# A change to a kernel

A Trainium2 kernel in Tile for eight cores. Each change is traced through the code before it is run; then its result is given, and at the end why.

## The inputs

From the reference program:

~~~python
kernel_name = 'mk_hybrid_d1_jaxref_r4_f223ac'
~~~

The reference program's inputs, by name, type and shape, before any split over the cores:

~~~text
L0_attn_a_hidden_states: bfloat16 [4, 512, 512]
L0_attn_a_Wq: bfloat16 [512, 512]
L0_attn_a_bq: bfloat16 [512]
L0_attn_a_Wk: bfloat16 [512, 512]
L0_attn_a_bk: bfloat16 [512]
L0_attn_a_Wv: bfloat16 [512, 512]
L0_attn_a_bv: bfloat16 [512]
L0_attn_a_Wo: bfloat16 [512, 512]
L0_attn_a_bo: bfloat16 [512]
L0_attn_a_truth_gate: bfloat16 [1]
L0_attn_a_balance_gate: bfloat16 [1]
L0_attn_a_order_gate: bfloat16 [1]
L0_attn_a_justice_gate: bfloat16 [1]
L0_attn_a_harmony_gate: bfloat16 [1]
L0_attn_b_in_proj_w: bfloat16 [1024, 512]
L0_attn_b_gate_proj_w: bfloat16 [1024, 512]
L0_attn_b_out_proj_w: bfloat16 [512, 1024]
L0_attn_b_conv_w: bfloat16 [1024, 4]
L0_attn_b_conv_b: bfloat16 [1024]
L0_attn_b_dt_w: bfloat16 [16, 64]
L0_attn_b_dt_b: bfloat16 [16]
L0_attn_b_A_log: bfloat16 [16, 64]
L0_attn_b_Bp: bfloat16 [16, 64]
L0_attn_b_Cp: bfloat16 [16, 64]
L0_attn_b_Dp: bfloat16 [16, 64]
L0_ffn_gate_w: bfloat16 [512, 1536]
L0_ffn_up_w: bfloat16 [512, 1536]
L0_ffn_down_w: bfloat16 [1536, 512]
L0_ffn_gate_scale: bfloat16 [1536]
L0_ffn_up_scale: bfloat16 [1536]
L0_ffn_down_scale: bfloat16 [512]
~~~

## The kernel

This version passes the check below. Lines that stand in the diff are not repeated here, as marked.

~~~python
import numpy as np
import concourse.bass as bass
from concourse import mybir
from concourse.masks import make_identity
BF = mybir.dt.bfloat16
F32 = mybir.dt.float32
U16 = mybir.dt.uint16
AF = mybir.ActivationFunctionType
ALU = mybir.AluOpType
AX = mybir.AxisListType
PAIR = ("core_a", "core_b")
ALL8 = ("core_a", "core_b", "hbm")
A_ = "L0_attn_a_"
B_ = "L0_attn_b_"
F_ = "L0_ffn_"
def input_shard_spec():
    return {
        A_ + "hidden_states": (PAIR, None, None),
        A_ + "Wq": (PAIR, "hbm"),
        A_ + "Wk": (PAIR, "hbm"),
        A_ + "Wv": (PAIR, "hbm"),
        A_ + "Wo": (PAIR, "hbm"),
        B_ + "in_proj_w": (ALL8, None),
        B_ + "gate_proj_w": (ALL8, None),
        B_ + "out_proj_w": (None, ALL8),
        F_ + "gate_w": (PAIR, "hbm"),
        F_ + "up_w": (PAIR, "hbm"),
        F_ + "down_w": (PAIR, "hbm"),
        F_ + "down_scale": ("hbm",),
    }
def kernel(tc, ins, outs):
    nc = tc.nc
    v, s, gp, pe, sy = nc.vector, nc.scalar, nc.gpsimd, nc.tensor, nc.sync
    out = outs[0][:, :, :].flatten_outer_dims()
    x = ins[A_ + "hidden_states"]
    prev = np.zeros((8, 8), np.float32)
    for r in range(1, 8, 2):
        prev[r, r - 1] = 1.0
    prev_t = nc.inline_tensor(prev, name="prev_onehot")
    pid_sy = sy.partition_id()
    pid_pe = pe.partition_id()
# ... lines 42 to 102 stand in the diff
        make_identity(nc, idn[:])
        mhalf = sb.tile([128, 4], F32, name="mhalf")
# ... lines 105 to 112 stand in the diff
        def layernorm(tiles, dsts):
            n = len(tiles)
            st = wk.tile([128, n, 6], F32, name="ln_st")
            ag = wk.tile([128, n, 2], F32, name="ln_ag")
            rs = wk.tile([128, n], F32, name="ln_rs")
            for i, t in enumerate(tiles):
                v.bn_stats(st[:, i, :], t)
                v.bn_aggr(ag[:, i, :], st[:, i, :])
            gp.tensor_scalar(rs[:], ag[:, :, 1], 1e-5, None, op0=ALU.add)
            gp.tensor_tensor(rs[:], rs[:], mhalf[:, 0:n], op=ALU.pow)
# ... lines 123 to 134 stand in the diff
            sem = dict(zip(order, cc.sems))
            def share(nm, src):
                inc = cc.remote_dma_broadcast_einops(
                    cc_tiles[nm][:], src, remote_sem=sem[nm], repeat="R p f -> S p R f"
# ... lines 139 to 159 stand in the diff
                layernorm([xt[2 * tp + i][:] for i in range(2)], [xn[i][:] for i in range(2)])
# ... lines 161 to 177 stand in the diff
            v.tensor_scalar(cst[:, 0:1], sig[:, 0:1], 0.5 * 0.05 / 512, 0.5 * 0.05 / 512, op0=ALU.mult, op1=ALU.add)
            isq = 1.0 / np.sqrt(32.0)
            v.tensor_scalar(
                cst[:, 1:2], sig[:, 1:2], float(-0.05 * isq), float(0.95 * isq), op0=ALU.mult, op1=ALU.add
# ... lines 182 to 226 stand in the diff
                v.tensor_tensor(
                    VA[:, t, :, 0:32],
                    p[:].rearrange("p (h d) -> p h d", d=32),
# ... lines 230 to 281 stand in the diff
                        )
# ... lines 283 to 420 stand in the diff
            dtw = sb.tile([128, 128], BF, name="dtw")
            gp.memset(dtw[:], 0.0)
            gp.tensor_copy(dtw[0:64, 0:127:18], dtwT[0:64, :])
            gp.tensor_copy(dtw[64:128, 1:128:18], dtwT[64:128, :])
            dtb = sb.tile([16, 1], F32, name="dtb")
            gp.tensor_copy(dtb[:], dtb0[:])
# ... lines 427 to 502 stand in the diff
                R = share(f"f{q}", fin[q][:])
                for c in range(2):
                    (sy, s)[c].dma_start(out=ov[q, :, 4 * c : 4 * c + 4, :], in_=R[:, 4 * c : 4 * c + 4, :])
            ffn(x3, write, "b")
            mp_cm.__exit__(None, None, None)
~~~

## The check

Each version is built for the chip and then run in the instruction-level simulator with its race detector on. The run must end, and the outputs must be finite and agree with the reference within bounds. A version can fail by a data race, a semaphore race, a deadlock, NaN or inf, wrong values, a read of memory that it has not written, or a refusal by the build. The simulator fills memory that was never written with NaN and refuses most reads of bytes that still belong to an earlier tile. Tile gives a tile its slot at its first write; tiles of one tag take their slots in the order in which the code first writes them, while other ready work may be reordered; a deadlock over slots is found when the kernel is built.

## Change 1, to the kernel above

~~~diff
--- before.py
+++ after.py
@@ -42,61 +42,69 @@
     h_sy = sy.snap(pid_sy % 2)
     q_off = pe.snap((pid_pe % 2) * 256)
     with tc.sbuf_pool(name="sb", bufs=1) as sb, tc.sbuf_pool(name="wk", bufs=3) as wk, tc.psum_pool(
-        name="ps", bufs=8
+        name="ps", bufs=2
     ) as ps:
         ap_cm = tc.sbuf_pool(name="ap", bufs=1)
         ap = ap_cm.__enter__()
-        def bank(shape, dt=F32):
-            return ps.tile(shape, dt, name="bank", tag="bank")
+        TAGS = {"mm": 2, "s": 2, "st": 3, "po": 1}
+        def bank(shape, dt=F32, tag="mm"):
+            return ps.tile(shape, dt, name="bk_" + tag, tag=tag, bufs=TAGS[tag])
+        qkv = ("k", "q", "v")
+        wraw = {}
+        for n in qkv:
+            wraw[n] = ap.tile([128, 256], BF, name="wraw_" + n)
         xt = [ap.tile([128, 512], BF, name=f"x{t}") for t in range(4)]
-        for t in range(4):
+        s.dma_start(out=wraw["k"][:], in_=ins[A_ + "Wk"][:, :])
+        sy.dma_start(out=xt[0][:], in_=x[0, 0:128, :])
+        s.dma_start(out=wraw["q"][:], in_=ins[A_ + "Wq"][:, :])
+        sy.dma_start(out=xt[1][:], in_=x[0, 128:256, :])
+        s.dma_start(out=wraw["v"][:], in_=ins[A_ + "Wv"][:, :])
+        for t in range(2, 4):
             sy.dma_start(out=xt[t][:], in_=x[0, 128 * t : 128 * t + 128, :])
-        wqkv_raw = ap.tile([128, 3, 256], BF, name="wqkv_raw")
-        for i, n in enumerate(("Wq", "Wk", "Wv")):
-            s.dma_start(out=wqkv_raw[:, i, :], in_=ins[A_ + n][:, :])
-        wo_raw = ap.tile([128, 256], BF, name="wo_raw")
-        s.dma_start(out=wo_raw[:], in_=ins[A_ + "Wo"][:, :])
         gates = ap.tile([128, 2], BF, name="gates")
         sy.dma_start(out=gates[:, 0:1], in_=ins[A_ + "order_gate"][:].partition_broadcast(128))
         sy.dma_start(out=gates[:, 1:2], in_=ins[A_ + "justice_gate"][:].partition_broadcast(128))
-        bvb = ap.tile([128, 512], BF, name="bvb")
-        sy.dma_start(out=bvb[:], in_=ins[A_ + "bv"][:].partition_broadcast(128))
         prm = ap.tile([128, 128], BF, name="prm")
-        bq_rows = lambda n: ins[n][:].rearrange("(t p) -> t p", p=128)
-        hp_rows = lambda n: ins[n][:, :].flatten().rearrange("(t p) -> t p", p=128)
-        sy.dma_start(out=prm[0:4, :], in_=bq_rows(A_ + "bq"))
-        sy.dma_start(out=prm[4:8, :], in_=bq_rows(A_ + "bk"))
+        v1 = lambda n: ins[n][:].rearrange("(t p) -> t p", p=128)
+        v2 = lambda n: ins[n][:, :].flatten().rearrange("(t p) -> t p", p=128)
+        sy.dma_start(out=prm[0:4, :], in_=v1(A_ + "bq"))
+        sy.dma_start(out=prm[4:8, :], in_=v1(A_ + "bk"))
+        wo_raw = ap.tile([128, 256], BF, name="wo_raw")
+        sy.dma_start(out=wo_raw[:], in_=ins[A_ + "Wo"][:, :])
         fraw = ap.tile([128, 3, 768], BF, name="fraw")
-        s.dma_start(out=fraw[:, 0, :], in_=ins[F_ + "gate_w"][:, :])
-        s.dma_start(out=fraw[:, 1, :], in_=ins[F_ + "up_w"][:, :])
-        s.dma_start(
+        sy.dma_start(out=fraw[:, 0, :], in_=ins[F_ + "gate_w"][:, :])
+        sy.dma_start(out=fraw[:, 1, :], in_=ins[F_ + "up_w"][:, :])
+        sy.dma_start(
             out=fraw[:, 2, :].rearrange("p (t c) -> p t c", t=3),
             in_=ins[F_ + "down_w"][:, :].rearrange("(t p) c -> p t c", p=128),
         )
+        bvb = ap.tile([128, 512], BF, name="bvb")
+        sy.dma_start(out=bvb[:], in_=ins[A_ + "bv"][:].partition_broadcast(128))
         dsb = ap.tile([128, 256], BF, name="dsb")
         sy.dma_start(out=dsb[:], in_=ins[F_ + "down_scale"][:].partition_broadcast(128))
         mraw = ap.tile([128, 3, 512], BF, name="mraw")
-        s.dma_start(out=mraw[:, 0, :], in_=ins[B_ + "in_proj_w"][:, :])
-        s.dma_start(out=mraw[:, 1, :], in_=ins[B_ + "gate_proj_w"][:, :])
-        s.dma_start(
+        sy.dma_start(out=mraw[:, 0, :], in_=ins[B_ + "in_proj_w"][:, :])
+        sy.dma_start(out=mraw[:, 1, :], in_=ins[B_ + "gate_proj_w"][:, :])
+        sy.dma_start(
             out=mraw[:, 2, :].rearrange("p (t c) -> p t c", t=4),
             in_=ins[B_ + "out_proj_w"][:, :].rearrange("(t p) c -> p t c", p=128),
         )
+        prm2 = ap.tile([72, 128], BF, name="prm2")
+        sy.dma_start(out=prm2[0:8, :], in_=v1(B_ + "conv_b"))
+        for i, n in enumerate(("A_log", "Bp", "Cp", "Dp", "dt_w")):
+            sy.dma_start(out=prm2[8 + 8 * i : 16 + 8 * i, :], in_=v2(B_ + n))
+        sy.dma_start(out=prm2[48:60, :], in_=v1(F_ + "gate_scale"))
+        sy.dma_start(out=prm2[60:72, :], in_=v1(F_ + "up_scale"))
+        cwr = ap.tile([8, 128, 4], BF, name="cwr")
+        sy.dma_start(out=cwr[:], in_=ins[B_ + "conv_w"][:, :].rearrange("(t p) k -> t p k", p=128))
+        dtb0 = ap.tile([16, 1], BF, name="dtb0")
+        sy.dma_start(out=dtb0[:], in_=ins[B_ + "dt_b"][:].unsqueeze(1))
         xo = ap.tile([128, 2, 512], BF, name="xo")
         sy.dma_start(
             out=xo[:], in_=x[0, bass.ds(h_sy * 256, 256), :].rearrange("(t p) d -> p t d", p=128)
         )
         bob = ap.tile([128, 512], BF, name="bob")
         sy.dma_start(out=bob[:], in_=ins[A_ + "bo"][:].partition_broadcast(128))
-        sy.dma_start(out=prm[8:16, :], in_=bq_rows(B_ + "conv_b"))
-        for i, n in enumerate(("A_log", "Bp", "Cp", "Dp", "dt_w")):
-            sy.dma_start(out=prm[16 + 8 * i : 24 + 8 * i, :], in_=hp_rows(B_ + n))
-        sy.dma_start(out=prm[56:68, :], in_=bq_rows(F_ + "gate_scale"))
-        sy.dma_start(out=prm[68:80, :], in_=bq_rows(F_ + "up_scale"))
-        cwr = sb.tile([8, 128, 4], BF, name="cwr")
-        sy.dma_start(out=cwr[:], in_=ins[B_ + "conv_w"][:, :].rearrange("(t p) k -> t p k", p=128))
-        dtb0 = sb.tile([16, 1], BF, name="dtb0")
-        sy.dma_start(out=dtb0[:], in_=ins[B_ + "dt_b"][:].unsqueeze(1))
         oneh = sb.tile([128, 8], F32, name="oneh")
         sy.dma_start(out=oneh[:], in_=prev_t[bass.ds(pid_sy, 1), :].to_broadcast([128, 8]))
         idn = sb.tile([128, 128], BF, name="idn")
@@ -105,8 +113,14 @@
         gp.memset(mhalf[:], -0.5)
         pos = ap.tile([128, 512], F32, name="pos")
         gp.iota(pos[:], pattern=[[1, 512]], base=0, channel_multiplier=0, allow_small_or_imprecise_dtypes=True)
-        def transpose4(dst, src, evac, scale=None):
-            p = bank([128, 4, 128], BF)
+        VA = ap.tile([128, 4, 16, 33], BF, name="VA")
+        gp.memset(VA[:, :, :, 32], 1.0)
+        mx = [ap.tile([128, 2, 128], F32, name=f"mx{u}") for u in range(4)]
+        for u in range(4):
+            gp.memset(mx[u][:], 0.0)
+            gp.memset(mx[u][:, :, 1:128:32], -1.0)
+        def transpose4(dst, src, evac, tag="mm"):
+            p = bank([128, 4, 128], BF, tag=tag)
             for k in range(4):
                 pe.transpose(p[:, k, :], src(k), idn[:])
             evac(dst, p[:])
@@ -123,12 +137,13 @@
             for i, t in enumerate(tiles):
                 v.tensor_scalar(dsts[i], t, ag[:, i, 0:1], rs[:, i : i + 1], op0=ALU.subtract, op1=ALU.mult)
         cc_tiles = {}
-        for nm, f in (("qkv", 768), ("wo", 256), ("ffn", 2304), ("mam", 1536), ("halo", 12)):
+        sizes = dict(k=256, q=256, v=256, wo=256, ffn=2304, mam=1536, halo=12)
+        for nm, f in sizes.items():
             cc_tiles[nm] = sb.tile([128, 8, f], BF, name="r_" + nm)
         cc_tiles["st"] = sb.tile([128, 8, 8], F32, name="r_st")
         cc_tiles["f0"] = sb.tile([128, 8, 512], BF, name="r_f0")
         cc_tiles["f1"] = sb.tile([128, 8, 512], BF, name="r_f1")
-        order = ["qkv", "wo", "ffn", "mam", "halo", "st", "f0", "f1"]
+        order = list(cc_tiles)
         with tc.collective(
             replica_groups=[list(range(8))], shared_outs=[cc_tiles[n][:] for n in order], sems=len(order)
         ) as cc:
@@ -139,21 +154,14 @@
                 )
                 cc.wait_inc(sem[nm], inc, acquire=[cc_tiles[nm][:]])
                 return cc_tiles[nm][:]
-            wqkv_t = ap.tile([128, 3, 2, 128], BF, name="wqkv_t")
-            for i in range(3):
-                p = bank([128, 2, 128], BF)
+            W = {}
+            for n in qkv:
+                wt = ap.tile([128, 2, 128], BF, name="wt_" + n)
+                p = bank([128, 2, 128], BF, tag="st")
                 for j in range(2):
-                    pe.transpose(p[:, j, :], wqkv_raw[:, i, 128 * j : 128 * j + 128], idn[:])
-                (v.tensor_copy if i % 2 == 0 else s.copy)(wqkv_t[:, i], p[:])
-            WQKV = share("qkv", wqkv_t[:].rearrange("p a b c -> p (a b c)")).rearrange(
-                "p r (a b c) -> p r a b c", a=3, b=2
-            )
-            wo_t = ap.tile([128, 2, 128], BF, name="wo_t")
-            p = bank([128, 2, 128], BF)
-            for j in range(2):
-                pe.transpose(p[:, j, :], wo_raw[:, 128 * j : 128 * j + 128], idn[:])
-            v.tensor_copy(wo_t[:], p[:])
-            WO = share("wo", wo_t[:].rearrange("p b c -> p (b c)")).rearrange("p (m h) (b c) -> p m h b c", h=2, b=2)
+                    pe.transpose(p[:, j, :], wraw[n][:, 128 * j : 128 * j + 128], idn[:])
+                s.copy(wt[:], p[:])
+                W[n] = share(n, wt[:].rearrange("p b c -> p (b c)")).rearrange("p (m h) (b c) -> p m h b c", h=2, b=2)
             xT = ap.tile([128, 4, 512], BF, name="xT")
             for tp in range(2):
                 xn = [wk.tile([128, 512], BF, name="xn") for _ in range(2)]
@@ -161,17 +169,8 @@
                 for i in range(2):
                     t = 2 * tp + i
                     transpose4(
-                        xT[:, :, 128 * t : 128 * t + 128],
-                        lambda k: xn[i][:, 128 * k : 128 * k + 128],
-                        s.copy if i else v.tensor_copy,
-                    )
-            pp = sb.tile([128, 80], F32, name="pp")
-            p = bank([128, 80], BF)
-            pe.transpose(p[:], prm[0:80, :], idn[0:80, 0:80])
-            v.tensor_copy(pp[:], p[:])
-            bq, bk, cb = pp[:, 0:4], pp[:, 4:8], pp[:, 8:16]
-            bpT, cpT, dpT, dtwT = pp[:, 24:32], pp[:, 32:40], pp[:, 40:48], pp[:, 48:56]
-            gsT, usT = pp[:, 56:68], pp[:, 68:80]
+                        xT[:, :, 128 * t : 128 * t + 128], lambda k: xn[i][:, 128 * k : 128 * k + 128], s.copy
+                    )
             sig = sb.tile([128, 2], F32, name="sig")
             s.activation(sig[:], gates[:], AF.Tanh, scale=0.5)
             cst = sb.tile([128, 2], F32, name="cst")
@@ -182,45 +181,42 @@
             )
             ob = ap.tile([128, 512], BF, name="ob")
             v.tensor_scalar(ob[:], pos[:], cst[:, 0:1], None, op0=ALU.mult)
-            msk = sb.tile([128, 5], F32, name="msk")
-            for r in range(5):
+            msk = ap.tile([128, 2], F32, name="msk")
+            for r in range(2):
                 v.reduce_sum(msk[:, r : r + 1], idn[:, r:128:32], axis=AX.X)
-            selw = ap.tile([128, 4, 512], BF, name="selw")
-            for g in range(4):
-                gp.tensor_scalar(
-                    selw[:, g, :], ob[:], msk[:, 4:5], msk[:, g : g + 1], op0=ALU.mult, op1=ALU.add
-                )
+            selw = ap.tile([128, 512], BF, name="selw")
+            v.tensor_scalar(selw[:], ob[:], msk[:, 1:2], msk[:, 0:1], op0=ALU.mult, op1=ALU.add)
+            pq = ap.tile([128, 8], F32, name="pq")
+            p = bank([128, 8], BF)
+            pe.transpose(p[:], prm[0:8, :], idn[0:8, 0:8])
+            v.tensor_copy(pq[:], p[:])
+            bq, bk = pq[:, 0:4], pq[:, 4:8]
             QT = ap.tile([128, 4, 256], BF, name="QT")
             KT = ap.tile([128, 4, 512], BF, name="KT")
-            VA = ap.tile([128, 4, 16, 33], BF, name="VA")
-            gp.memset(VA[:], 1.0)
-            for m in range(4):
+            def proj_kq(m):
                 p = bank([128, 512])
                 for k in range(4):
                     pe.matmul(
-                        p[:], lhsT=WQKV[:, 2 * m + k // 2, 1, k % 2, :], rhs=xT[:, k, :], start=k == 0, stop=k == 3
+                        p[:], lhsT=W["k"][:, m, k // 2, k % 2, :], rhs=xT[:, k, :], start=k == 0, stop=k == 3
                     )
                 s.activation(KT[:, m, :], p[:], AF.Identity, bias=bk[:, m : m + 1])
                 p = bank([128, 256])
                 for k in range(4):
                     pe.matmul(
                         p[:],
-                        lhsT=WQKV[:, 2 * m + k // 2, 0, k % 2, :],
+                        lhsT=W["q"][:, m, k // 2, k % 2, :],
                         rhs=xT[:, k, bass.ds(q_off, 256)],
                         start=k == 0,
                         stop=k == 3,
                     )
-                v.tensor_scalar(
-                    QT[:, m, :], p[:], bq[:, m : m + 1], cst[:, 1:2], op0=ALU.add, op1=ALU.mult
-                )
-            WV = WQKV.rearrange("p (m h) a b c -> p m h a b c", h=2)
-            for t in range(4):
+                v.tensor_scalar(QT[:, m, :], p[:], bq[:, m : m + 1], cst[:, 1:2], op0=ALU.add, op1=ALU.mult)
+            def proj_v(t):
                 p = bank([128, 512])
                 for k in range(4):
                     pe.matmul(
                         p[:].rearrange("p (m c) -> p m c", m=4),
                         lhsT=xT[:, k, 128 * t : 128 * t + 128],
-                        rhs=WV[:, :, k // 2, 2, k % 2, :],
+                        rhs=W["v"][:, :, k // 2, k % 2, :],
                         start=k == 0,
                         stop=k == 3,
                     )
@@ -230,52 +226,16 @@
                     bvb[:].rearrange("p (h d) -> p h d", d=32),
                     op=ALU.add,
                 )
-            ff_t = ap.tile([128, 3, 768], BF, name="ff_t")
-            for i in range(3):
-                e16 = wk.tile([128, 768], U16, name="e16", bufs=2)
-                mg = wk.tile([128, 768], BF, name="mg", bufs=2)
-                sm = wk.tile([128, 768], F32, name="smag", bufs=2)
-                v.tensor_single_scalar(e16[:], fraw[:, i, :].bitcast(U16), 0x7F80, op=ALU.bitwise_and)
-                v.tensor_scalar(
-                    mg[:], e16[:].bitcast(BF), 2.0**-6, 1.5 * 2.0**20, op0=ALU.max, op1=ALU.mult
-                )
-                e = gp if i < 2 else v
-                e.tensor_tensor(sm[:], fraw[:, i, :], mg[:], op=ALU.add)
-                e.tensor_tensor(ff_t[:, i, :], sm[:], mg[:], op=ALU.subtract)
-            v.tensor_tensor(
-                ff_t[:, 2, :].rearrange("p (t c) -> p t c", t=3),
-                ff_t[:, 2, :].rearrange("p (t c) -> p t c", t=3),
-                dsb[:].unsqueeze(1).to_broadcast([128, 3, 256]),
-                op=ALU.mult,
-            )
-            FW = share("ffn", ff_t[:].rearrange("p a b -> p (a b)")).rearrange("p r (a b) -> p r a b", a=3)
-            mm_t = ap.tile([128, 3, 512], BF, name="mm_t")
-            for i in range(3):
-                p = bank([128, 4, 128], BF)
-                for k in range(4):
-                    pe.transpose(p[:, k, :], mraw[:, i, 128 * k : 128 * k + 128], idn[:])
-                if i < 2:
-                    s.copy(mm_t[:, i, :], p[:].rearrange("p k c -> p (k c)"))
-                else:
-                    s.mul(mm_t[:, i, :], p[:].rearrange("p k c -> p (k c)"), 0.5)
-            MW = share("mam", mm_t[:].rearrange("p a b -> p (a b)")).rearrange("p r (a k c) -> p r a k c", a=3, k=4)
-            xb = ap.tile([128, 2, 512], F32, name="xb")
-            gp.tensor_tensor(xb[:], xo[:], bob[:].unsqueeze(1).to_broadcast([128, 2, 512]), op=ALU.add)
-            att = [ap.tile([128, 512], BF, name=f"att{q}") for q in range(2)]
-            mx = [ap.tile([128, 128], F32, name=f"mx{u}") for u in range(4)]
-            for u in range(4):
-                gp.memset(mx[u][:], 0.0)
-                gp.memset(mx[u][:, 4:128:32], -1.0)
             negT = {}
-            def unit_max(u):
-                qt, hh = u // 2, u % 2
-                for g in (2 * hh, 2 * hh + 1):
+            def smax(g):
+                for q in range(2):
                     for i in range(4):
-                        p = bank([128, 512])
+                        r = slice(32 * i, 32 * i + 32)
+                        p = bank([128, 512], tag="s")
                         pe.matmul(
                             p[:],
-                            lhsT=QT[32 * i : 32 * i + 32, g, 128 * qt : 128 * qt + 128],
-                            rhs=KT[32 * i : 32 * i + 32, g, :],
+                            lhsT=QT[r, g, 128 * q : 128 * q + 128],
+                            rhs=KT[r, g, :],
                             start=True,
                             stop=True,
                             tile_position=(32 * i, 0),
@@ -283,138 +243,125 @@
                         junk = wk.tile([128, 512], BF, name="junk")
                         v.tensor_tensor_reduce(
                             junk[:], p[:], ob[:], 1.0, -3.0e38, ALU.add, ALU.max,
-                            accum_out=mx[u][:, 32 * i + g : 32 * i + g + 1],
+                            accum_out=mx[g][:, q, 32 * i : 32 * i + 1],
                         )
-                nb = wk.tile([128, 128], BF, name="nb")
-                v.tensor_scalar(nb[:], mx[u][:], -1.0, None, op0=ALU.mult)
-                p = bank([128, 128], BF)
-                pe.transpose(p[:], nb[:], idn[:])
-                nt = wk.tile([128, 128], BF, name="nt")
-                v.tensor_copy(nt[:], p[:])
-                negT[u] = nt
-            def unit_rest(u):
-                qt, hh = u // 2, u % 2
-                po = bank([128, 8, 33])
-                for g in (2 * hh, 2 * hh + 1):
-                    for i in range(4):
-                        hd = 4 * g + i
-                        p = bank([128, 4, 128])
-                        r = slice(32 * i, 32 * i + 32)
-                        for k in range(4):
-                            pe.matmul(
-                                p[:, k, :],
-                                lhsT=KT[r, g, 128 * k : 128 * k + 128],
-                                rhs=QT[r, g, 128 * qt : 128 * qt + 128],
-                                start=True,
-                                stop=False,
-                                tile_position=(32 * i, 0),
-                            )
-                            pe.matmul(
-                                p[:, k, :],
-                                lhsT=selw[r, g, 128 * k : 128 * k + 128],
-                                rhs=negT[u][r, :],
-                                start=False,
-                                stop=True,
-                                tile_position=(32 * i, 0),
-                            )
-                        pt = wk.tile([128, 4, 128], BF, name="pt")
-                        s.activation(pt[:], p[:], AF.Exp)
-                        for k in range(4):
-                            pe.matmul(
-                                po[:, hd - 8 * hh, :],
-                                lhsT=pt[:, k, :],
-                                rhs=VA[:, k, hd, :],
-                                start=k == 0,
-                                stop=k == 3,
-                            )
-                rc = wk.tile([128, 8], F32, name="rc")
-                v.reciprocal(rc[:], po[:, :, 32])
-                v.tensor_tensor(
-                    att[qt][:, 256 * hh : 256 * hh + 256].rearrange("p (h d) -> p h d", d=32),
-                    po[:, :, 0:32],
-                    rc[:].unsqueeze(2).to_broadcast([128, 8, 32]),
-                    op=ALU.mult,
-                )
-            x1 = sb.tile([128, 2, 512], F32, name="x1")
-            aT = sb.tile([128, 4, 256], BF, name="aT")
-            def attn_out(qt):
-                transpose4(
-                    aT[:, :, 128 * qt : 128 * qt + 128],
-                    lambda k: att[qt][:, 128 * k : 128 * k + 128],
-                    v.tensor_copy,
-                )
-                p = bank([128, 512])
-                for k in range(4):
-                    pe.matmul(
-                        p[:].rearrange("p (m c) -> p m c", m=4),
-                        lhsT=aT[:, k, 128 * qt : 128 * qt + 128],
-                        rhs=WO[:, :, k // 2, k % 2, :],
-                        start=k == 0,
-                        stop=k == 3,
-                    )
-                v.tensor_tensor(x1[:, qt, :], p[:], xb[:, qt, :], op=ALU.add)
-            unit_max(0)
-            unit_max(1)
-            unit_rest(0)
-            unit_max(2)
-            unit_rest(1)
-            attn_out(0)
-            unit_max(3)
-            unit_rest(2)
-            unit_rest(3)
-            attn_out(1)
-            ap_cm.__exit__(None, None, None)
-            mp_cm = tc.sbuf_pool(name="mp", bufs=1, reuse_waits="tile")
-            mp = mp_cm.__enter__()
-            def ln_T(src, dst, off=0):
+                nb = wk.tile([128, 2, 128], BF, name="nb")
+                v.tensor_scalar(nb[:], mx[g][:], -1.0, None, op0=ALU.mult)
+                p = bank([128, 2, 128], BF)
                 for q in range(2):
-                    xn = wk.tile([128, 512], BF, name="xn")
-                    layernorm([src[:, q, :]], [xn[:]])
-                    transpose4(
-                        dst[:, :, off + 128 * q : off + 128 * q + 128],
-                        lambda k: xn[:, 128 * k : 128 * k + 128],
-                        v.tensor_copy,
-                    )
-            def ffn(src, write, nm):
-                fT = mp.tile([128, 4, 256], BF, name="fT")
-                ln_T(src, fT)
-                hT = mp.tile([128, 12, 256], BF, name="hT")
-                for i in range(12):
-                    h, c = i // 6, 128 * (i % 6)
-                    pg, pu = bank([128, 256]), bank([128, 256])
-                    for w, p in ((0, pg), (1, pu)):
-                        for k in range(4):
-                            pe.matmul(
-                                p[:], lhsT=FW[:, 2 * k + h, w, c : c + 128], rhs=fT[:, k, :], start=k == 0, stop=k == 3
-                            )
-                    gl = wk.tile([128, 256], BF, name="gl")
-                    s.activation(gl[:], pg[:], AF.Silu, scale=gsT[:, i : i + 1])
-                    v.scalar_tensor_tensor(hT[:, i, :], pu[:], usT[:, i : i + 1], gl[:], op0=ALU.mult, op1=ALU.mult)
-                DW = FW.rearrange("p (g h) a (t c) -> p g h a t c", h=2, t=3)
+                    pe.transpose(p[:, q, :], nb[:, q, :], idn[:])
+                nt = wk.tile([128, 256], BF, name="nt")
+                v.tensor_copy(nt[:], p[:].rearrange("p a b -> p (a b)"))
+                negT[g] = nt
+            att = [ap.tile([128, 512], BF, name=f"att{q}") for q in range(2)]
+            def rest(g):
+                po = bank([128, 2, 4, 33], tag="po")
+                pts = {}
+                for pr_ in ((0, 1, 2), (3,)):
+                    for kk in range(2):
+                        ban = {i: bank([128, 2, 256], tag="st") for i in pr_}
+                        for j in range(2):
+                            k = 2 * kk + j
+                            for i in pr_:
+                                r = slice(32 * i, 32 * i + 32)
+                                pe.matmul(
+                                    ban[i][:, j, :], lhsT=KT[r, g, 128 * k : 128 * k + 128], rhs=QT[r, g, :],
+                                    start=True, stop=False, tile_position=(32 * i, 0),
+                                )
+                            for i in pr_:
+                                r = slice(32 * i, 32 * i + 32)
+                                pe.matmul(
+                                    ban[i][:, j, :], lhsT=selw[r, 128 * k : 128 * k + 128], rhs=negT[g][r, :],
+                                    start=False, stop=True, tile_position=(32 * i, 0),
+                                )
+                        for i in pr_:
+                            pt = wk.tile([128, 2, 256], BF, name="pt", bufs=8)
+                            s.activation(pt[:], ban[i][:], AF.Exp)
+                            pts[i, kk] = pt
+                    for i in pr_:
+                        for q in range(2):
+                            for k in range(4):
+                                pe.matmul(
+                                    po[:, q, i, :],
+                                    lhsT=pts[i, k // 2][:, k % 2, 128 * q : 128 * q + 128],
+                                    rhs=VA[:, k, 4 * g + i, :],
+                                    start=k == 0,
+                                    stop=k == 3,
+                                )
+                rc = wk.tile([128, 2, 4], F32, name="rc")
+                v.reciprocal(rc[:], po[:, :, :, 32])
                 for q in range(2):
-                    p = bank([128, 512])
-                    for i in range(12):
-                        pe.matmul(
-                            p[:].rearrange("p (h c) -> p h c", h=2),
-                            lhsT=hT[:, i, 128 * q : 128 * q + 128],
-                            rhs=DW[:, i // 3, :, 2, i % 3, :],
-                            start=i == 0,
-                            stop=i == 11,
-                        )
-                    write(q, p)
-            x2 = sb.tile([128, 2, 512], F32, name="x2")
-            ffn(x1, lambda q, p: v.tensor_tensor(x2[:, q, :], p[:], x1[:, q, :], op=ALU.add), "a")
-            acf = sb.tile([128, 8], F32, name="acf")
-            s.activation(acf[:], pp[:, 16:24], AF.Exp)
-            v.tensor_scalar(acf[:], acf[:], -1.0, None, op0=ALU.mult)
-            bc = sb.tile([128, 8], F32, name="bc")
-            v.tensor_tensor(bc[:], bpT, cpT, op=ALU.mult)
+                    v.tensor_tensor(
+                        att[q][:, 128 * g : 128 * g + 128].rearrange("p (h d) -> p h d", d=32),
+                        po[:, q, :, 0:32],
+                        rc[:, q, :].unsqueeze(2).to_broadcast([128, 4, 32]),
+                        op=ALU.mult,
+                    )
+            proj_kq(0)
+            smax(0)
+            proj_kq(1)
+            for t in range(4):
+                proj_v(t)
+            smax(1)
+            wo_t = ap.tile([128, 2, 128], BF, name="wo_t")
+            p = bank([128, 2, 128], BF, tag="st")
+            for j in range(2):
+                pe.transpose(p[:, j, :], wo_raw[:, 128 * j : 128 * j + 128], idn[:])
+            s.copy(wo_t[:], p[:])
+            WO = share("wo", wo_t[:].rearrange("p b c -> p (b c)")).rearrange("p (m h) (b c) -> p m h b c", h=2, b=2)
+            ff_t = ap.tile([128, 3, 768], BF, name="ff_t")
+            for i in (1, 2, 0):
+                e16 = wk.tile([128, 768], U16, name="e16", bufs=2)
+                mg = wk.tile([128, 768], BF, name="mg", bufs=2)
+                sm = wk.tile([128, 768], F32, name="smag", bufs=2)
+                v.tensor_single_scalar(e16[:], fraw[:, i, :].bitcast(U16), 0x7F80, op=ALU.bitwise_and)
+                v.tensor_scalar(mg[:], e16[:].bitcast(BF), 2.0**-6, 1.5 * 2.0**20, op0=ALU.max, op1=ALU.mult)
+                e = gp if i > 0 else v
+                e.tensor_tensor(sm[:], fraw[:, i, :], mg[:], op=ALU.add)
+                e.tensor_tensor(ff_t[:, i, :], sm[:], mg[:], op=ALU.subtract)
+                if i == 2:
+                    v.tensor_tensor(
+                        ff_t[:, 2, :].rearrange("p (t c) -> p t c", t=3),
+                        ff_t[:, 2, :].rearrange("p (t c) -> p t c", t=3),
+                        dsb[:].unsqueeze(1).to_broadcast([128, 3, 256]),
+                        op=ALU.mult,
+                    )
+            FW = share("ffn", ff_t[:].rearrange("p a b -> p (a b)")).rearrange("p r (a b) -> p r a b", a=3)
+            rest(0)
+            proj_kq(2)
+            smax(2)
+            rest(1)
+            mm_t = ap.tile([128, 3, 512], BF, name="mm_t")
+            for i in range(3):
+                p = bank([128, 4, 128], BF)
+                for k in range(4):
+                    pe.transpose(p[:, k, :], mraw[:, i, 128 * k : 128 * k + 128], idn[:])
+                if i < 2:
+                    s.copy(mm_t[:, i, :], p[:].rearrange("p k c -> p (k c)"))
+                else:
+                    s.mul(mm_t[:, i, :], p[:].rearrange("p k c -> p (k c)"), 0.5)
+            MW = share("mam", mm_t[:].rearrange("p a b -> p (a b)")).rearrange("p r (a k c) -> p r a k c", a=3, k=4)
+            proj_kq(3)
+            smax(3)
+            pp = sb.tile([128, 72], F32, name="pp")
+            p = bank([128, 72], BF)
+            pe.transpose(p[:], prm2[:], idn[0:72, 0:72])
+            v.tensor_copy(pp[:], p[:])
+            cb, bpT, cpT, dpT, dtwT = pp[:, 0:8], pp[:, 16:24], pp[:, 24:32], pp[:, 32:40], pp[:, 40:48]
+            gsT, usT = pp[:, 48:60], pp[:, 60:72]
             p = bank([128, 4, 8], BF)
             for k in range(4):
                 pe.transpose(p[:, k, :], cwr[:, :, k], idn[0:8, 0:8])
             cw = sb.tile([128, 4, 8], F32, name="cw")
             v.tensor_copy(cw[:], p[:])
-            dg = mp.tile([128, 8, 4, 128], BF, name="dg")
+            acf = sb.tile([128, 8], F32, name="acf")
+            s.activation(acf[:], pp[:, 8:16], AF.Exp)
+            gp.tensor_scalar(acf[:], acf[:], -1.0, None, op0=ALU.mult)
+            bc = sb.tile([128, 8], F32, name="bc")
+            gp.tensor_tensor(bc[:], bpT, cpT, op=ALU.mult)
+            xb = ap.tile([128, 2, 512], F32, name="xb")
+            gp.tensor_tensor(xb[:], xo[:], bob[:].unsqueeze(1).to_broadcast([128, 2, 512]), op=ALU.add)
+            dg = sb.tile([128, 8, 4, 128], BF, name="dg")
             for t in range(8):
                 for k in range(4):
                     gp.tensor_scalar(dg[:, t, k, :], idn[:], cw[:, k, t : t + 1], None, op0=ALU.mult)
@@ -427,76 +374,157 @@
             hsel = sb.tile([16, 16, 64], BF, name="hsel")
             gp.tensor_copy(hsel[:], idn[0:16, 0:16].unsqueeze(2).to_broadcast([16, 16, 64]))
             hself = hsel[:].rearrange("p h c -> p (h c)")
+            rest(2)
+            rest(3)
+            x1 = sb.tile([128, 2, 512], F32, name="x1")
+            aT = ap.tile([128, 4, 256], BF, name="aT")
+            for q in range(2):
+                transpose4(
+                    aT[:, :, 128 * q : 128 * q + 128],
+                    lambda k: att[q][:, 128 * k : 128 * k + 128],
+                    v.tensor_copy,
+                    tag="s",
+                )
+                p = bank([128, 512], tag="s")
+                for k in range(4):
+                    pe.matmul(
+                        p[:].rearrange("p (m c) -> p m c", m=4),
+                        lhsT=aT[:, k, 128 * q : 128 * q + 128],
+                        rhs=WO[:, :, k // 2, k % 2, :],
+                        start=k == 0,
+                        stop=k == 3,
+                    )
+                v.tensor_tensor(x1[:, q, :], p[:], xb[:, q, :], op=ALU.add)
+            ap_cm.__exit__(None, None, None)
+            mp_cm = tc.sbuf_pool(name="mp", bufs=1, reuse_waits="tile")
+            mp = mp_cm.__enter__()
+            def ln_T(src, dst, q, off=0):
+                xn = wk.tile([128, 512], BF, name="xn")
+                layernorm([src[:, q, :]], [xn[:]])
+                transpose4(
+                    dst[:, :, off + 128 * q : off + 128 * q + 128],
+                    lambda k: xn[:, 128 * k : 128 * k + 128],
+                    s.copy,
+                )
+            def ffn(src, write, nm):
+                fT = mp.tile([128, 4, 256], BF, name="fT")
+                hT = mp.tile([128, 12, 256], BF, name="hT")
+                DW = FW.rearrange("p (g h) a (t c) -> p g h a t c", h=2, t=3)
+                for q in range(2):
+                    ln_T(src, fT, q)
+                for q in range(2):
+                    cs = slice(128 * q, 128 * q + 128)
+                    for i in range(12):
+                        h, c = i // 6, 128 * (i % 6)
+                        p = bank([128, 2, 128], tag="st")
+                        for w in range(2):
+                            for k in range(4):
+                                pe.matmul(
+                                    p[:, w, :], lhsT=FW[:, 2 * k + h, w, c : c + 128], rhs=fT[:, k, cs],
+                                    start=k == 0, stop=k == 3,
+                                )
+                        gl = wk.tile([128, 128], BF, name="gl")
+                        s.activation(gl[:], p[:, 0, :], AF.Silu, scale=gsT[:, i : i + 1])
+                        v.scalar_tensor_tensor(
+                            hT[:, i, cs], p[:, 1, :], usT[:, i : i + 1], gl[:], op0=ALU.mult, op1=ALU.mult
+                        )
+                    p = bank([128, 512], tag="s")
+                    for i in range(12):
+                        pe.matmul(
+                            p[:].rearrange("p (h c) -> p h c", h=2),
+                            lhsT=hT[:, i, cs],
+                            rhs=DW[:, i // 3, :, 2, i % 3, :],
+                            start=i == 0,
+                            stop=i == 11,
+                        )
+                    write(q, p)
+            x2 = sb.tile([128, 2, 512], F32, name="x2")
+            ffn(x1, lambda q, p: v.tensor_tensor(x2[:, q, :], p[:], x1[:, q, :], op=ALU.add), "a")
             mT = mp.tile([128, 4, 259], BF, name="mT")
-            ln_T(x2, mT, off=3)
-            hl = sb.tile([128, 4, 3], BF, name="hl")
+            for q in range(2):
+                ln_T(x2, mT, q, off=3)
+            hl = mp.tile([128, 4, 3], BF, name="hl")
             v.tensor_copy(hl[:], mT[:, :, 256:259])
             HL = share("halo", hl[:].rearrange("p k c -> p (k c)"))
+            hm = mp.tile([128, 8, 12], F32, name="hm")
+            v.tensor_tensor(hm[:], HL, oneh[:].unsqueeze(2).to_broadcast([128, 8, 12]), op=ALU.mult)
+            hr = mp.tile([128, 12], F32, name="hr")
+            v.reduce_sum(hr[:], hm[:].rearrange("p r f -> p f r"), axis=AX.X)
+            mH = mp.tile([128, 4, 3], BF, name="mH")
+            v.tensor_copy(mH[:], hr[:].rearrange("p (k c) -> p k c", k=4))
+            pr = mp.tile([128, 8, 260], BF, name="pr")
+            X = mp.tile([128, 8, 256], BF, name="X")
             tg = mp.tile([128, 8, 256], BF, name="tg")
             for t in range(8):
-                p = bank([128, 256])
+                p = bank([128, 256], tag="st")
+                for k in range(4):
+                    pe.matmul(p[:], lhsT=MW[:, t, 0, k, :], rhs=mT[:, k, 3:259], start=k == 0, stop=k == 3)
+                s.copy(pr[:, t, 3:259], p[:])
+            ph = bank([128, 8, 3], tag="po")
+            for t in range(8):
+                for k in range(4):
+                    pe.matmul(ph[:, t, :], lhsT=MW[:, t, 0, k, :], rhs=mH[:, k, :], start=k == 0, stop=k == 3)
+            v.tensor_copy(pr[:, :, 0:3], ph[:])
+            pd = bank([16, 256], tag="po")
+            for t in range(8):
+                p = bank([128, 256], tag="st")
+                for k in range(4):
+                    pe.matmul(p[:], lhsT=dg[:, t, k, :], rhs=pr[:, t, k : k + 256], start=k == 0, stop=k == 3)
+                s.activation(X[:, t, :], p[:], AF.Silu, bias=cb[:, t : t + 1])
+            for t in range(8):
+                pe.matmul(pd[:], lhsT=dtw[:, 16 * t : 16 * t + 16], rhs=X[:, t, :], start=t == 0, stop=t == 7)
+            for t in range(8):
+                p = bank([128, 256], tag="s")
                 for k in range(4):
                     pe.matmul(p[:], lhsT=MW[:, t, 1, k, :], rhs=mT[:, k, 3:259], start=k == 0, stop=k == 3)
                 s.activation(tg[:, t, :], p[:], AF.Tanh, scale=0.5)
-            hm = mp.tile([128, 8, 12], F32, name="hm")
-            v.tensor_tensor(hm[:], HL[:], oneh[:].unsqueeze(2).to_broadcast([128, 8, 12]), op=ALU.mult)
-            hr = sb.tile([128, 12], F32, name="hr")
-            v.reduce_sum(hr[:], hm[:].rearrange("p r f -> p f r"), axis=AX.X)
-            v.tensor_copy(mT[:, :, 0:3], hr[:].rearrange("p (k c) -> p k c", k=4))
-            pr = mp.tile([128, 8, 260], BF, name="pr")
-            X = mp.tile([128, 8, 256], BF, name="X")
-            for t in range(8):
-                p = bank([128, 259])
-                for k in range(4):
-                    pe.matmul(p[:], lhsT=MW[:, t, 0, k, :], rhs=mT[:, k, :], start=k == 0, stop=k == 3)
-                v.tensor_copy(pr[:, t, 0:259], p[:])
-                p = bank([128, 256])
-                for k in range(4):
-                    pe.matmul(p[:], lhsT=dg[:, t, k, :], rhs=pr[:, t, k : k + 256], start=k == 0, stop=k == 3)
-                s.activation(X[:, t, :], p[:], AF.Silu, bias=cb[:, t : t + 1])
-            pd = bank([16, 256])
-            for t in range(8):
-                pe.matmul(pd[:], lhsT=dtw[:, 16 * t : 16 * t + 16], rhs=X[:, t, :], start=t == 0, stop=t == 7)
-            sp = sb.tile([16, 256], BF, name="sp")
-            s.activation(sp[:], pd[:], AF.Softplus, bias=dtb[:])
-            dec = mp.tile([128, 8, 256], F32, name="dec")
-            drv = mp.tile([128, 8, 256], F32, name="drv")
-            fs = sb.tile([128, 8], F32, name="fs")
-            for t in range(8):
-                p = bank([128, 256])
-                pe.matmul(p[:], lhsT=hself[:, 128 * t : 128 * t + 128], rhs=sp[:], start=True, stop=True)
-                s.activation(dec[:, t, :], p[:], AF.Exp, scale=acf[:, t : t + 1])
-                v.scalar_tensor_tensor(drv[:, t, :], p[:], bc[:, t : t + 1], X[:, t, :], op0=ALU.mult, op1=ALU.mult)
+            sp = mp.tile([16, 2, 256], BF, name="sp")
+            s.activation(sp[:, 0, :], pd[:], AF.Softplus, bias=dtb[:])
+            zr = mp.tile([16, 256], BF, name="zr")
+            gp.memset(zr[:], 0.0)
+            v.tensor_tensor_scan(sp[:, 1, :], sp[:, 0, :], zr[:], 0.0, op0=ALU.add, op1=ALU.add)
+            dec = mp.tile([128, 8, 2, 256], F32, name="dec")
+            y = mp.tile([128, 8, 256], F32, name="y")
+            fs = mp.tile([128, 8], F32, name="fs")
+            for t in range(8):
+                p = bank([128, 2, 256], tag="st")
+                for c in range(2):
+                    pe.matmul(
+                        p[:, c, :], lhsT=hself[:, 128 * t : 128 * t + 128], rhs=sp[:, c, :], start=True, stop=True
+                    )
+                s.activation(dec[:, t], p[:], AF.Exp, scale=acf[:, t : t + 1])
+                drv = wk.tile([128, 256], F32, name="drv")
+                v.scalar_tensor_tensor(drv[:], p[:, 0, :], bc[:, t : t + 1], X[:, t, :], op0=ALU.mult, op1=ALU.mult)
                 s1 = wk.tile([128, 256], F32, name="s1")
-                v.tensor_tensor_scan(s1[:], dec[:, t, :], drv[:, t, :], 0.0, op0=ALU.mult, op1=ALU.add)
+                v.tensor_tensor_scan(s1[:], dec[:, t, 0, :], drv[:], 0.0, op0=ALU.mult, op1=ALU.add)
                 gp.tensor_copy(fs[:, t : t + 1], s1[:, 255:256])
+                v.scalar_tensor_tensor(y[:, t, :], X[:, t, :], dpT[:, t : t + 1], s1[:], op0=ALU.mult, op1=ALU.add)
             FS = share("st", fs[:])
-            sm8 = sb.tile([128, 8, 8], F32, name="sm8")
-            v.tensor_tensor(sm8[:], FS[:], oneh[:].unsqueeze(2).to_broadcast([128, 8, 8]), op=ALU.mult)
-            si = sb.tile([128, 8], F32, name="si")
+            sm8 = mp.tile([128, 8, 8], F32, name="sm8")
+            v.tensor_tensor(sm8[:], FS, oneh[:].unsqueeze(2).to_broadcast([128, 8, 8]), op=ALU.mult)
+            si = mp.tile([128, 8], F32, name="si")
             v.reduce_sum(si[:], sm8[:].rearrange("p r f -> p f r"), axis=AX.X)
             cT = mp.tile([128, 8, 256], BF, name="cT")
             for t in range(8):
-                s2 = wk.tile([128, 256], BF, name="s2")
-                v.tensor_tensor_scan(
-                    s2[:], dec[:, t, :], drv[:, t, :], si[:, t : t + 1], op0=ALU.mult, op1=ALU.add
+                y2 = wk.tile([128, 256], BF, name="y2")
+                v.scalar_tensor_tensor(
+                    y2[:], dec[:, t, 1, :], si[:, t : t + 1], y[:, t, :], op0=ALU.mult, op1=ALU.add
                 )
-                y = wk.tile([128, 256], BF, name="y")
-                v.scalar_tensor_tensor(y[:], X[:, t, :], dpT[:, t : t + 1], s2[:], op0=ALU.mult, op1=ALU.add)
-                v.scalar_tensor_tensor(cT[:, t, :], tg[:, t, :], 1.0, y[:], op0=ALU.add, op1=ALU.mult)
+                v.scalar_tensor_tensor(cT[:, t, :], tg[:, t, :], 1.0, y2[:], op0=ALU.add, op1=ALU.mult)
             x3 = mp.tile([128, 2, 512], F32, name="x3")
-            for q in range(2):
-                p = bank([128, 512])
-                for t in range(8):
+            po_ = [bank([128, 512], tag="s") for _ in range(2)]
+            for t in range(8):
+                for q in range(2):
                     pe.matmul(
-                        p[:],
+                        po_[q][:],
                         lhsT=cT[:, t, 128 * q : 128 * q + 128],
                         rhs=MW[:, t, 2, :, :].rearrange("p k c -> p (k c)"),
                         start=t == 0,
                         stop=t == 7,
                     )
-                v.tensor_tensor(x3[:, q, :], p[:], x2[:, q, :], op=ALU.add)
-            fin = [sb.tile([128, 512], BF, name=f"fin{q}") for q in range(2)]
+            for q in range(2):
+                v.tensor_tensor(x3[:, q, :], po_[q][:], x2[:, q, :], op=ALU.add)
+            fin = [mp.tile([128, 512], BF, name=f"fin{q}") for q in range(2)]
             ov = out.rearrange("(r q p) d -> q p r d", r=8, q=2)
             def write(q, p):
                 v.tensor_tensor(fin[q][:], p[:], x3[:, q, :], op=ALU.add)
~~~

### Trace

1. Hunks in order.
 - PSUM: tag `bank` with 8 slots becomes `TAGS = {"mm": 2, "s": 2, "st": 3, "po": 1}`.
 - Loads: `wqkv_raw` becomes three `wraw` tiles; most loads move to `sy`; `prm` is split into `prm` and `prm2`; `cwr`, `dtb0` move to `ap`.
 - `VA` gets ones only in column 32; `mx` becomes [128,2,128] per head group.
 - Collective: `qkv` becomes `k`, `q`, `v`; ten semaphores.
 - Attention: units by head group g with both query halves; `selw` is one [128,512] tile; `pt` has 8 slots.
 - FFN: each `q` separately, gate and up in one bank.
 - Mamba: halo product in `mH`/`ph`; second scan replaced by a cumulative sum of `sp`; small tiles move to `mp`, `dg` moves to `sb`.

2. PSUM count. 2+2+3+1 = 8 banks. The largest tiles, [128,512] and [128,2,256] in F32, take 2048 bytes, exactly one bank. Closed.

3. Parameter rows. `prm[0:4]` is bq and `prm[4:8]` bk; the transpose reads only `prm[0:8, :]`. `prm2`: conv_b 0:8, A_log 8:16, Bp 16:24, Cp 24:32, Dp 32:40, dt_w 40:48, gate_scale 48:60, up_scale 60:72. Names: `cb` 0:8, `bpT` 16:24, `cpT` 24:32, `dpT` 32:40, `dtwT` 40:48, `gsT` 48:60, `usT` 60:72, and `acf` reads 8:16. All 72 rows are written.

4. Shares. Old K weight was `WQKV[:, 2 * m + k // 2, 1, k % 2, :]`; new is `W["k"][:, m, k // 2, k % 2, :]` over "(m h)" with h=2, so rank 2m+k//2 again. `order = list(cc_tiles)` is taken after `st`, `f0`, `f1` are added, so every name has a semaphore of its own, and each name is shared once. The issuing inside the collective is a library matter; the call has the same form with a two-dimensional source.

5. Does the bias row trick survive? `msk[:, 0]` is 1 on partitions 0,32,64,96, and `msk[:, 1]` on 1,33,65,97. So `selw` row 32i is 1 and row 32i+1 is `ob`. `mx` holds the maximum in column 32i and -1 in 32i+1; after multiplying by -1, `nt` row 32i is -max and row 32i+1 is +1. The product adds ob(key) - max(query). The other rows are zero on both sides. For g=3, column 32i is still used, in `mx[3]`; no aliasing between groups.

6. Row tiles in `rest(0)`. First trip kk=0, j=0: `ban[0..2]` are three `st` slots, one row tile each; KT matmuls start, selw matmuls stop. At j=1, `start=True` clears the bank's written bits, as the Trainium skill's PSUM page says, but the j=0 half is finished and its data stays. Could two row tiles hit one bank at once? i=0,1,2 sit in different banks; a slot passes to another i only after the Exp that reads it. Last trip, pr_=(3,): one slot per kk. In `smax`, each i has its own `s` tile, and reuse follows the DVE read.

7. Slots and deadlock. `st`: three banks needed together, each freed by its Exp, which needs only `pt`. `pt`: 6 for (0,1,2), then 2, so 8 per group; the next group's first waits for the previous PV of i=0, earlier on PE. `nt`, three slots: `smax(3)` needs the slot of `negT[0]`, whose last reader is in `rest(0)`, already earlier. `po`, one slot: the next group waits for `rc` and the two multiplies. `ph` is released by its copy to `pr`, then `pd` is first written after all X. The two `po_` tiles need both `s` slots, free once the Tanh reads of `tg` are done. No cycle.

8. PV. `pts[i, k // 2][:, k % 2, 128q...]` is key block k for query half q; `VA[:, k, 4 * g + i, :]` has columns 0:32 from `proj_v` and 32 from the memset. `po[:, q, i, :]` groups run one after another in the bank; 2*4*33*4 = 1056 bytes. `att[q][:, 128g...]` gives head order 4g+i, so `aT` block k matches the old one.

9. FFN. `p[:, 0]` closes before `p[:, 1]` starts in the same bank. ScalarE and VectorE both read that bank; Tile's bank tracking orders them. `hT[:, i, cs]` is written for all 12 i before the down product of that q.

10. Halo. `mT[:, :, 0:3]` is now never written; is it read? The products read `3:259` and `hl` reads `256:259`. `pr` 3:259 comes from `s.copy`, 0:3 from `ph` with `mH`; the convolution reads k to k+255, at most 258. Column 259 is unread.

11. Scan rewrite. `sp[:, 1]` is the running sum of `sp[:, 0]` with `zr` zero. `dec[:, t, 1]` = exp(a·sum), the product of decays through each step. `y` = X·D + s1, `y2` = decay·si + y, which by linearity is the scan seeded with `si`. Rounding the sum to bf16: relative 2^-9, so an exponent of -5 is off by about 0.01, on a term already e^-5; large sums give near zero. The old code likewise wrote a scan to bf16 (`s2`), so that output dtype builds. `dec[:, t]` and `p` are both [128,2,256].

12. FF shards: order 1,2,0, with gp for 1 and 2; the `dsb` multiply comes after group 2's subtract. Pool touches no PSUM: `acf`, `bc`, `dg`, `dtw` all read SBUF. `dtb0` and `cwr` are read before `ap` exits.

13. Space, in 32-byte steps. `sb`: shared tiles 94656, the rest 19584 (dg 8192, x1, x2 8192, hsel 2048), sum 114240. `wk`: 38624 (pt 8192, smag 6144, xn, junk, e16, mg, drv, s1 3072 each, nb, nt, y2 1536 each, gl 768, small 480). `ap`: 60672. `mp`: 59808 (dec 16384, y 8192, hT 6144, others). Limit about 208 KiB = 212992. With `mp`: 212672, which fits by 320. With `ap` and full `sb` and `wk`: 213536, which is 544 over.

14. Does the second sum really occur? `x2` (4096) and `gl`, `drv`, `s1`, `y2` (8448) are first written after `ap_cm.__exit__`. Since a slot is given at first write, the `ap` phase holds 213536 - 12544 = 200992. If whole pools were laid out beforehand, the build would refuse. The printed lines do not settle which; slots at first write favour a fit, and the Trainium skill gives the limit only approximately.

15. Weighing. No value, order, slot or unwritten-read fault remains. The riskiest new access is the bf16 cumulative sum into `dec[:, t, 1, :]`, closed by its use only in `y2` with a decaying factor; the convolution's read of `pr` 0:3 is closed by `v.tensor_copy(pr[:, :, 0:3], ph[:])`. The remaining doubt is space, a refusal by the build if pools are sized whole. The forecast is a pass.

Verdict before the run: it passes the check (chance of passing: 75 in 100).

### Result

The version was refused by the build.

~~~text
ValueError: Not enough space for pool "ap" with 59.25 kb per partition, max_allocated=0 in MemoryType.SB. There was 58.5625 kb per partition left
Pool allocated at kernel.py:59
~~~

## Trying a fix

Step 13 found it; step 14 wrongly dismissed it. The message's 59.25 kb is `ap`'s 60672 bytes; 58.5625 kb left is 59968. The shortage is 704, against 544 counted: pools are reserved whole. Two `drv` slots return 1024 from `wk`, also helping `mp`.

~~~diff
--- before.py
+++ after.py
@@ -494,5 +494,5 @@
                     )
                 s.activation(dec[:, t], p[:], AF.Exp, scale=acf[:, t : t + 1])
-                drv = wk.tile([128, 256], F32, name="drv")
+                drv = wk.tile([128, 256], F32, name="drv", bufs=2)
                 v.scalar_tensor_tensor(drv[:], p[:, 0, :], bc[:, t : t + 1], X[:, t, :], op0=ALU.mult, op1=ALU.mult)
                 s1 = wk.tile([128, 256], F32, name="s1")
~~~

Left for `ap` becomes 60992 bytes against 60672, a margin of 320; `mp` at 59808 gains 1184. Each `drv` is written and last read on VectorE in the same trip, so a third trip waits only for an earlier scan and no slot cycle arises. The remaining risk is a fault the refusal hid, such as the bf16 running sum or the collective shares. Chance of passing: 81 in 100.

The patched version passed the check.

The run confirms that 1024 bytes freed in `wk` let the build place the pools, and the outputs agree with the reference; the patched version was not run on a chip. The patch cures the fault and gives up one `drv` slot. The forecast's "gains 1184" is false: `mp` gains 1024, and 1184 is its new margin. Seven `pt` slots would likewise free 1024, which was not run.

## Why change 1 failed

An SBUF pool is charged whole while it is open, including tiles first written only after a nested pool closes. Among these are `x2` in `sb` and `gl`, `drv`, `s1`, `y2` in `wk`, 12544 bytes together. Without them `ap` would fit. The rule comes from the message joined to the sums of the printed tiles, not from a skill page.

Before the change, `dg` and `drv` were in `mp`, which opens only after `ap` closes, and `pt` had three slots. The change moved `dg` to `sb` and `drv` to `wk`, and raised `pt` to eight slots, so all three add to what is open beside `ap`.

On a chip. The build refuses this version, so no program exists and nothing reaches a chip.

The trace in hindsight. Step 13 nearly had the answer with "213536, which is 544 over". Step 14 then dismissed it: "slots at first write favour a fit". It took the rule by which a tile receives a slot for the rule by which a pool's size is reserved, without checking. `sb` and `wk` are opened in the outer `with` and stay open around `ap_cm.__enter__()`; only `mp` is opened after `ap` closes. That nesting, beside a sum over the limit, pointed to refusal before the run.

Step 13's limit of 212992 was also too high. The room left implies 114240 + 38624 + 59968 = 212832, which is 160 less; the source of the 160 is not shown. On that figure its "fits by 320" for `mp` becomes 160, not run; in the patched version it is 1184. Step 15 named the refusal as a remaining doubt but ranked a pass above it. The patched version passed, so no second fault was hidden from the check.

To carry over. When a change moves, adds or enlarges tiles in SBUF pools, or adds slots, sum all pools open together: for each tag, its slots times its largest tile, including tags first written after a nested pool closes. A total over the limit is a refusal, whatever the slot timing.
